# A change to a kernel

A Trainium2 kernel in raw Bass. Each change is traced through the code before it is run; then its result is given, and at the end why.

## The inputs

The reference program's inputs, by name, type and shape:

~~~text
x: float32 [2, 2048, 512]
cond_512: float32 [2, 256]
itok_BxS_0_999: int32 [2, 2048]
itok_BxS_0_4: int32 [2, 2048]
cond_64: float32 [2, 64]
fside_Bx32_0: float32 [2, 32]
mask_BxS_ik0: int32 [2, 2048]
L0_cond_weight: float32 [512, 512]
L0_cond_bias: float32 [512]
L0_cond_affine_w: float32 [512, 256]
L0_cond_affine_b: float32 [512]
L0_attn_alpha: float32 [1, 1, 512]
L0_attn_fc_w: float32 [512, 512]
L0_attn_fc_b: float32 [512]
L0_attn_fc_r_w: float32 [512, 512]
L0_attn_fc_r_b: float32 [512]
L0_attn_fc_i_w: float32 [512, 512]
L0_attn_fc_i_b: float32 [512]
L0_attn_fc_gate_w: float32 [512, 512]
L0_attn_fc_gate_b: float32 [512]
L0_attn_norm_w: float32 [512]
L0_attn_norm2_w: float32 [512]
L0_attn_mlp_gate_w: float32 [1536, 512]
L0_attn_mlp_gate_b: float32 [1536]
L0_attn_mlp_fc_w: float32 [1536, 512]
L0_attn_mlp_fc_b: float32 [1536]
L0_attn_out_w: float32 [512, 1536]
L0_attn_out_b: float32 [512]
L0_cond2_pw_g: float32 [500, 512]
L0_cond2_pw_b: float32 [500, 512]
L0_cond2_cp_g: float32 [5, 512]
L0_cond2_cp_b: float32 [5, 512]
L0_cond2_tm_g: float32 [5, 512]
L0_cond2_tm_b: float32 [5, 512]
L0_cond2_ms_g: float32 [3, 512]
L0_cond2_ms_b: float32 [3, 512]
L0_cond2_mem_W1: float32 [256, 512]
L0_cond2_mem_b1: float32 [512]
L0_cond2_mem_W2: float32 [512, 512]
L0_cond2_mem_b2: float32 [512]
L0_cond2_mem_g: float32 [512]
L0_cond2_mem_be: float32 [512]
L0_cond2_noi_W1: float32 [64, 512]
L0_cond2_noi_b1: float32 [512]
L0_cond2_noi_W2: float32 [512, 512]
L0_cond2_noi_b2: float32 [512]
L0_cond2_noi_g: float32 [512]
L0_cond2_noi_be: float32 [512]
L0_cond2_res_W1: float32 [32, 512]
L0_cond2_res_b1: float32 [512]
L0_cond2_res_W2: float32 [512, 512]
L0_cond2_res_b2: float32 [512]
L0_cond2_res_g: float32 [512]
L0_cond2_res_be: float32 [512]
L0_cond2_int_W1: float32 [3072, 512]
L0_cond2_int_b1: float32 [512]
L0_cond2_int_W2: float32 [512, 512]
L0_cond2_int_b2: float32 [512]
L0_cond2_int_g: float32 [512]
L0_cond2_int_be: float32 [512]
L0_cond2_aw: float32 [6]
L0_ffn_rhs: float32 [512, 512]
~~~

## The kernel

This version passes the check below. Parts that the changes do not touch are left out, as marked.

~~~python
import concourse.bass as bass
from concourse import mybir
from contextlib import ExitStack
F32 = mybir.dt.float32
F32R = mybir.dt.float32r
BF16 = mybir.dt.bfloat16
I32 = mybir.dt.int32
ALU = mybir.AluOpType
ACT = mybir.ActivationFunctionType
AX = mybir.AxisListType
RMAX = bass.bass_isa.ReduceOp.max
P = 128
D = 512
KT = D // P
# ... lines 15 to 17 left out
NB = TOK // BT
# ... lines 19 to 88 left out
def attention_half(nc, block, following, ps, vec, v, ident, ones, eps6, ins, xT, hs2_d):
    sems = []
    mem = ExitStack()
    with mem:
# ... lines 93 to 97 left out
        with nc.sbuf_tensor("attn_stage", [P, 5, 2, KT, D], F32) as stage:
            raw = stage[:, :, 1]
        cw = sb("cond_w", [P, 2, KT, D], F32R)
        gw = sb("gate_w", [P, 4, 2, KT, D], F32R)
        xin = sb("xin", [P, KT, BT])
        xr = sb("x_parts", [P, 2, KT, BT], F32R)
        y = sb("y", [P, 2, KT, BT])
        hr = sb("h_parts", [P, 2, 2, KT, BT], F32R)
        hf = sb("h_full", [P, KT, BT])
        rstd = sb("rstd1", [P, BT])
        tr = sb("tanh_r", [P, BT])
        ti = sb("tanh_i", [P, 2, BT])
        a = sb("decay", [P, KT, BT])
        a2 = sb("decay_sq", [P, KT, BT])
        u = sb("u", [P, KT, BT])
        so = sb("scan_out", [P, KT, BT])
        gl = sb("gelu_out", [P, 2, BT])
        tab = sb("block_tab", [P, NB, 2 * KT])
        cur = sb("cur_tab", [P, 2, 2 * KT])
        keep = sb("keep", [P, NB])
        carry = sb("carry", [P, KT, 1])
        small = sb("small", [P, 96])
        half_b = sb("half_b", [P, 2 * KT])
        aff = y[:, 1, 0:2, :]
        condT = small[:, 0:4]
        sty = small[:, 4:12].rearrange("p (k b) -> p k b", b=BATCH)
        sty2 = small[:, 12:20].rearrange("p (k b) -> p k b", b=BATCH)
        dem = small[:, 20:28].rearrange("p (k b) -> p k b", b=BATCH)
        mhalf = small[:, 28:36]
        c4 = small[:, 36:40]
        sp_t = [small[:, 40 + 4 * i:44 + 4 * i] for i in range(4)]
        quarter = small[:, 60:61]
        wsq = hf
        s_small, s_wsq = [sem(f"small_loaded{n}") for n in range(4)], sem("cond_w_squared")
        s_vec, s_cond, s_aff, s_ident = s_small
        s_sty_ps, s_dem_ps, s_dem_in, s_dem = sem("style_ps"), sem("demod_ps"), sem("demod_in"), sem("demod_done")
        s_dch, s_sp, s_tab, s_c4 = sem("setup_dve_chain"), sem("softplus_act"), sem("tab_done"), sem("decay_rate")
        s_abs, s_sty, s_sty2 = sem("alpha_abs"), sem("style_done"), sem("style_squared")
        names = ["cond_wT", "fc_wT", "fc_r_wT", "fc_i_wT", "fc_gate_wT"]
        parts = [cw] + [gw[:, n] for n in range(4)]
        w_loaded = [sem(f"w1_loaded{n}") for n in range(5)]
        w_high, w_low = sem("w1_high"), sem("w1_low")
        def w_scale(n, k):
            return v("norm_w", k) if n else 1.0
        x_loaded, x_high, x_low = sem("x_loaded"), sem("x_high"), sem("x_low")
        y_ps, y_evac, y_clip, y_sq = sem("y_ps"), sem("y_evac"), sem("y_clipped"), sem("y_squared")
        cur_done = sem("cur_tab_done")
        sq_add, ms_ps, rms, rinv = sem("sq_added"), sem("mean_sq_ps"), sem("rms_done"), sem("rstd_done")
        h_full, h_high, h_low = sem("h_full_done"), sem("h_high"), sem("h_low")
        hs_ps, r_ps, i_ps, g_ps = sem("hs_ps"), sem("r_ps"), sem("i_ps"), sem("gate_ps")
        r_evac, i_evac, a_exp, a_min = sem("r_evac"), sem("i_evac"), sem("decay_exp"), sem("decay_min")
        i_one, a_sq, u_done, q_done = sem("i_plus_one"), sem("decay_squared"), sem("u_done"), sem("q_done")
        s_done, carry_s, scanned, g_evac = sem("s_done"), sem("carry_done"), sem("scanned"), sem("gate_evac")
        og_done, hs2_done, hs2_stored = sem("og_done"), sem("hs2_done"), sem("hs2_stored")
        C, HS, R, I = ps[0:2], ps[2:4], ps[4:6], ps[6:8]
        G = [R[0], I[0], R[1], I[1]]
        YB = [[C[0], C[1], HS[0], HS[1]], [C[0], C[1], C[0], C[1]]]
# ... lines 155 to 161 stand in the diff
                if not (isinstance(b, int) and b == 0):
                    sp.wait_ge(x_low, KT * b)
                sp.dma_start(xin[:], xT[:, :, bass.ts(b, BT)]).then_inc(x_loaded, 16)
            early, run = mlp["sync"](sp)
            def body(b, q, nxt, nxt2):
                if nxt2:
                    load(b + 2)
                if not nxt:
                    early()
                sp.wait_ge(hs2_done, KT * (b + 1))
                sp.dma_start(hs2_d[:, :, bass.ts(b, BT)], u[:]).then_inc(hs2_stored, 16)
            def load_weights(n):
                sp.dma_start(raw[:, n], ins[names[n]].rearrange("(k p) o -> p k o", p=P)).then_inc(w_loaded[n], 16)
            def prepare():
                sp.dma_start(vec[:], ins["vec"]).then_inc(s_vec, 16)
                sp.dma_start(condT, ins["condT"]).then_inc(s_cond, 16)
                sp.dma_start(aff, ins["affT"].rearrange("(k p) o -> p k o", p=P)).then_inc(s_aff, 16)
                load(0)
                load_weights(1)
                load(1)
                load_weights(2)
                load_weights(3)
                load_weights(4)
                sp.dma_start(ident[:], ins["ident"]).then_inc(s_ident, 16)
                sp.wait_ge(s_ident, 16)
            two_ahead(sp, prepare, body)
            run()
        @block.tensor
        def _(pe):
            early, run = mlp["tensor"](pe)
            def project_early(b, m):
                for k in range(KT):
                    if m == 0:
                        if b == 0:
                            pe.wait_ge(w_low, k + 1)
                        pe.wait_ge(x_high, KT * b + k + 1)
                        pe.wait_ge(x_low, KT * b + k + 1)
                    for n, (s, t) in enumerate(PASSES):
                        i = pe.matmul(YB[b][m][:], cw[:, s, k, m * P:(m + 1) * P], XP[b][:, t, k, :],
                                      start=k == 0 and n == 0, stop=k == KT - 1 and n == 2)
                i.then_inc(y_ps, 1)
            def project(b):
                pe.wait_ge(x_high, KT * (b + 1))
                pe.wait_ge(x_low, KT * (b + 1))
                for m in range(KT):
                    pe.wait_ge(y_evac, KT * b + max(m - 1, 0))
                    if m == 0:
                        pe.wait_ge(rms, b)
                    for k in range(KT):
                        for n, (s, t) in enumerate(PASSES):
                            i = pe.matmul(C[m % 2][:], cw[:, s, k, m * P:(m + 1) * P], xr[:, t, k, :],
                                          start=k == 0 and n == 0, stop=k == KT - 1 and n == 2)
                    i.then_inc(y_ps, 1)
            def mean_square(b, dst=C[0]):
                pe.wait_ge(sq_add, 3 * (b + 1))
                pe.matmul(dst[:], ones[:], hf[:, 0, :], start=True, stop=True).then_inc(ms_ps, 1)
            def product(q, bank, w, m, done, first=False):
                for k in range(KT):
                    if first:
                        pe.wait_ge(h_high, k + 1)
                        pe.wait_ge(h_low, k + 1)
                    for n, (s, t) in enumerate(PASSES):
                        i = pe.matmul(bank[:], gw[:, w, s, k, m * P:(m + 1) * P], hr[:, q, t, k, :],
                                      start=k == 0 and n == 0, stop=k == KT - 1 and n == 2)
                i.then_inc(done, 1)
            def gates(b, q, m):
                if m == 0:
                    if isinstance(b, int) and b == 0:
                        pe.wait_ge(rms, 1)
                        pe.wait_ge(y_evac, KT)
                        pe.wait_ge(w_low, KT * 2)
                    else:
                        pe.wait_ge(h_high, KT * (b + 1))
                        pe.wait_ge(h_low, KT * (b + 1))
                pe.wait_ge(u_done, KT * b + max(m - 1, 0))
                product(q, HS[m % 2], 0, m, hs_ps, isinstance(b, int) and b == 0 and m == 0)
                early = isinstance(b, int) and b == 0 and m == 0
                if m < 2:
                    pe.wait_ge(g_evac, KT * b)
                else:
                    pe.wait_ge(r_evac, KT * b + m - 1)
                if early:
                    pe.wait_ge(w_low, KT * 3)
                product(q, R[m % 2], 1, m, r_ps)
                if m >= 2:
                    pe.wait_ge(i_evac, KT * b + m - 1)
                if early:
                    pe.wait_ge(w_low, KT * 4)
                product(q, I[m % 2], 2, m, i_ps)
            def body(b, q, nxt, nxt2):
                if nxt and not (isinstance(b, int) and b == 0):
                    project(b + 1)
                gates(b, q, 0)
# ... lines 255 to 261 stand in the diff
                    pe.wait_ge(w_low, KT * 5)
                for m in range(KT):
                    pe.wait_ge((r_evac, i_evac)[m % 2], KT * b + 3 + m // 2)
                    product(q, G[m], 3, m, g_ps)
            def prepare():
                pe.wait_ge(s_cond, 16)
                pe.wait_ge(s_aff, 16)
                for m in range(KT):
                    for k in range(2):
                        i = pe.matmul(I[0][:, 2 * m:2 * m + 2], aff[:, k, m * P:(m + 1) * P],
                                      condT[:, 2 * k:2 * k + 2], start=k == 0, stop=k == 1)
                i.then_inc(s_sty_ps, 1)
                pe.wait_ge(s_wsq, KT)
                pe.wait_ge(s_sty2, 1)
                for m in range(KT):
                    for k in range(KT):
                        i = pe.matmul(I[1][:, 2 * m:2 * m + 2], wsq[:, k, m * P:(m + 1) * P],
                                      sty2[:, k, :], start=k == 0, stop=k == KT - 1)
                i.then_inc(s_dem_ps, 1)
                for m in range(KT):
                    project_early(0, m)
                for m in range(KT):
                    if m < 2:
                        pe.wait_ge(y_evac, m + 1)
                    else:
                        pe.wait_ge(y_evac, KT + m - 1)
                    project_early(1, m)
                    if m == 0:
                        mean_square(0, MS0)
            two_ahead(pe, prepare, body)
            run()
        @block.scalar
        def _(act):
            early, run = mlp["scalar"](act)
            def x_parts(b, q):
                act.wait_ge(x_loaded, 16 * (b + 1))
                act.wait_ge(cur_done, b - 1)
                act.wait_ge(y_ps, KT * b)
                for k in range(KT):
                    act.activation(xr[:, 0, k, :], xin[:, k, :], ACT.Copy,
                                   scale=cur[:, q, k:k + 1]).then_inc(x_high, 1)
            def y_tile(b, q, m):
                if not (isinstance(b, int) and b < 2):
                    act.wait_ge(hs2_done, KT * (b - 2) + m + 1)
                act.wait_ge(y_ps, KT * b + m + 1)
                act.activation(y[:, q, m, :], C[m % 2][:], ACT.Identity, scale=cur[:, q, KT + m:KT + m + 1],
                               bias=v("cond_bias", m)).then_inc(y_evac, 1)
            def squares(b, q):
                act.wait_ge(h_high, KT * b)
                act.wait_ge(h_low, KT * b)
                for m in range(KT):
                    act.wait_ge(y_clip, KT * b + m + 1)
                    act.activation(hf[:, m, :], y[:, q, m, :], ACT.Square).then_inc(y_sq, 1)
            def root(b):
                act.wait_ge(ms_ps, b + 1)
                act.wait_ge(h_full, KT * b)
                act.activation(rstd[:], C[0][:], ACT.Sqrt, bias=eps6).then_inc(rms, 1)
            def h_parts(b, q):
                if not (isinstance(b, int) and b < 2):
                    act.wait_ge(g_ps, KT * (b - 1))
                for k in range(KT):
                    act.wait_ge(h_full, KT * b + k + 1)
                    act.activation(hr[:, q, 0, k, :], hf[:, k, :], ACT.Copy).then_inc(h_high, 1)
            def decay(b, q, m):
                act.wait_ge(r_ps, KT * b + m + 1)
                if not (isinstance(b, int) and b == 0 and m == 0):
                    act.wait_ge(a_exp, KT * b + m)
                act.activation(tr[:], R[m % 2][:], ACT.Tanh, scale=0.5, bias=half_b[:, m:m + 1]).then_inc(r_evac, 1)
                act.wait_ge(i_ps, KT * b + m + 1)
                act.wait_ge(u_done, KT * b + max(m - 1, 0))
                act.activation(ti[:, m % 2, :], I[m % 2][:], ACT.Tanh, scale=0.5,
                               bias=half_b[:, KT + m:KT + m + 1]).then_inc(i_evac, 1)
                act.wait_ge(r_evac, KT * b + m + 1)
                act.wait_ge(scanned, KT * b)
                act.activation(a[:, m, :], tr[:], ACT.Exp, scale=c4[:, m:m + 1],
                               bias=c4[:, m:m + 1]).then_inc(a_exp, 1)
            def body(b, q, nxt, nxt2):
                if nxt:
                    if isinstance(b, int) and b == 0:
                        y_early(1, 2)
                        y_early(1, 3)
                    else:
                        for m in range(KT):
                            y_tile(b + 1, 1 - q, m)
                    squares(b + 1, 1 - q)
                if nxt2:
                    x_parts(b + 2, q)
                decay(b, q, 0)
                if nxt:
                    root(b + 1)
                else:
                    early(0)
                decay(b, q, 1)
                if nxt:
                    h_parts(b + 1, 1 - q)
                else:
                    early(1)
                decay(b, q, 2)
                if not nxt:
                    early(2)
                decay(b, q, 3)
                if not nxt:
                    early(3)
                for m in range(KT):
# ... lines 366 to 371 stand in the diff
                    act.activation(gl[:, m % 2, :], G[m][:], ACT.Gelu, bias=v("gate_b", m)).then_inc(g_evac, 1)
            def split_high(n, ks=range(KT)):
                act.wait_ge(w_loaded[n], 16)
                for k in ks:
                    act.activation(parts[n][:, 0, k], raw[:, n, k], ACT.Copy, scale=w_scale(n, k)).then_inc(w_high, 1)
            def x_early(b):
                act.wait_ge(x_loaded, 16 * (b + 1))
                act.wait_ge(s_sty, BATCH)
                for k in range(KT):
                    act.activation(XP[b][:, 0, k, :], xin[:, k, :], ACT.Copy, scale=sty[:, k, 0:1]).then_inc(x_high, 1)
            def y_early(b, m):
                act.wait_ge(y_ps, KT * b + m + 1)
                act.activation(y[:, b, m, :], YB[b][m][:], ACT.Identity, scale=dem[:, m, 0:1],
                               bias=v("cond_bias", m)).then_inc(y_evac, 1)
            def square_early(m):
                act.wait_ge(y_clip, m + 1)
                act.activation(hf[:, m, :], y[:, 0, m, :], ACT.Square).then_inc(y_sq, 1)
            def prepare():
                act.dma_start(raw[:, 0], ins[names[0]].rearrange("(k p) o -> p k o", p=P)).then_inc(w_loaded[0], 16)
                act.wait_ge(s_abs, 1)
                act.activation(sp_t[1], sp_t[0], ACT.Exp, scale=-1.0).then_inc(s_sp, 1)
                act.wait_ge(s_sp, 1)
                act.activation(sp_t[2], sp_t[1], ACT.Ln, bias=1.0).then_inc(s_sp, 1)
                act.wait_ge(w_loaded[0], 16)
                for k in range(KT):
                    act.activation(wsq[:, k], raw[:, 0, k], ACT.Square).then_inc(s_wsq, 1)
                split_high(0)
                x_early(0)
                split_high(1)
                act.wait_ge(s_dem, 1)
                act.wait_ge(s_dem_ps, 1)
                y_early(0, 0)
                x_early(1)
                y_early(0, 1)
                split_high(2, range(0, 2))
                y_early(0, 2)
                square_early(0)
                square_early(1)
                y_early(0, 3)
                square_early(2)
                square_early(3)
                split_high(2, range(2, KT))
                y_early(1, 0)
                act.wait_ge(ms_ps, 1)
                act.activation(rstd[:], MS0[:], ACT.Sqrt, bias=eps6).then_inc(rms, 1)
                y_early(1, 1)
                split_high(3)
                h_parts(0, 0)
                split_high(4)
                act.wait_ge(s_c4, 2)
            two_ahead(act, prepare, body)
            run()
        @block.gpsimd
        def _(pool):
            def body(b, q, nxt, nxt2):
                for m in range(KT):
                    pool.wait_ge(a_min, KT * b + m + 1)
                    pool.wait_ge(s_done, KT * b)
                    pool.tensor_tensor(a2[:, m, :], a[:, m, :], a[:, m, :], ALU.mult).then_inc(a_sq, 1)
                for m in range(KT):
                    pool.wait_ge(og_done, KT * b + m + 1)
                    pool.tensor_tensor(u[:, m, :], u[:, m, :], y[:, q, m, :], ALU.add).then_inc(hs2_done, 1)
# ... lines 434 to 439 left out
        def _(dve):
            early, run = mlp["vector"](dve)
# ... lines 442 to 466 left out
            def normalise(b, q):
                dve.wait_ge(rms, b + 1)
                dve.reciprocal(rstd[:], rstd[:]).then_inc(rinv, 1)
                dve.wait_ge(rinv, b + 1)
                for k in range(KT):
                    dve.tensor_tensor(hf[:, k, :], y[:, q, k, :], rstd[:], ALU.mult).then_inc(h_full, 1)
                for k in range(KT):
                    dve.wait_ge(h_high, KT * b + k + 1)
                    dve.tensor_tensor(hr[:, q, 1, k, :], hf[:, k, :], hr[:, q, 0, k, :].bitcast(F32),
                                      ALU.subtract).then_inc(h_low, 1)
            def tile(b, q, m):
# ... lines 478 to 481 left out
                if m == 0:
                    dve.wait_ge(hs2_stored, 16 * b)
                dve.scalar_tensor_tensor(out=u[:, m, :], in0=HS[m % 2][:], scalar=v("fc_b", m),
                                         in1=ti[:, m % 2, :], op0=ALU.add, op1=ALU.mult).then_inc(u_done, 1)
                dve.wait_ge(a_exp, KT * b + m + 1)
                dve.tensor_scalar(a[:, m, :], a[:, m, :], 1.0, None, ALU.min).then_inc(a_min, 1)
            def body(b, q, nxt, nxt2):
# ... lines 489 to 497 left out
                if nxt:
                    normalise(b + 1, 1 - q)
                else:
                    early(0)
                for m in range(1, KT):
                    tile(b, q, m)
                    if not nxt:
                        early(m)
# ... lines 506 to 508 left out
                for m in range(KT):
                    dve.wait_ge(q_done, KT * b + m + 1)
                    dve.wait_ge(u_done, KT * b + m + 1)
                    dve.tensor_tensor(u[:, m, :], u[:, m, :], a2[:, m, :], ALU.mult).then_inc(s_done, 1)
                for m in range(KT):
# ... lines 514 to 516 left out
                    dve.wait_ge(og_done, KT * b)
                    dve.tensor_tensor_scan(so[:, m, :], a[:, m, :], u[:, m, :], carry[:, m, :],
                                           ALU.mult, ALU.add).then_inc(scanned, 1)
                for m in range(KT):
                    dve.wait_ge(scanned, KT * b + m + 1)
                    dve.wait_ge(g_evac, KT * b + m + 1)
                    dve.tensor_tensor(u[:, m, :], so[:, m, :], gl[:, m % 2, :], ALU.mult).then_inc(og_done, 1)
# ... lines 524 to 531 left out
            def prepare():
# ... lines 533 to 578 left out
                normalise(0, 0)
# ... lines 580 to 584 left out
def mlp_half(nc, at, sems, att, ps, vec, v, ident, ones, eps6, ins, x_nat, hs2_d, x1_d, out_v):
# ... lines 586 to 613 left out
    g_ps, f_ps, g_evac, p_full = sem("mlp_gate_ps"), sem("mlp_fc_ps"), sem("gelu2_done"), sem("p_full_done")
# ... lines 615 to 623 left out
    last_of = {"gate": g_ps, "fc": f_ps, "out": o_ps, "tokens": t_ps, "x1": r1, "hs2": r2, "stored": x_stored,
               "product": p_full, "gelu": g_evac, "h_full": h_full, "h_high": h_high, "h_low": h_low, "mean": ms_ps}
# ... lines 626 to 632 left out
    def sync_program(sp):
# ... lines 634 to 639 left out
        def early():
            sp.wait_ge(att["h_high"], KT * NB)
            sp.wait_ge(att["h_low"], KT * NB)
            load(0, 0)
            sp.wait_ge(att["projected"], KT * NB)
            load_weights(0)
            load_weights(1)
            for done in ("hs", "r", "i"):
                sp.wait_ge(att[done], KT * NB)
            for n in (2, 3, 4):
                load_weights(n)
            sp.wait_ge(att["gates"], KT * NB)
            for n in (5, 6):
                load_weights(n)
        def first():
            load(1, 1)
            sp.wait_ge(att["stored"], 16 * NB)
# ... lines 657 to 672 left out
        return early, run
    def tensor_program(pe):
        last_early, ready, tokens, last_run = ffn["tensor"](pe, last_of, FB)
        def mean_square(b, bank):
            pe.wait_ge(sq_add, 3 * (b + 1))
            pe.matmul(bank[:], ones[:], hf[:, 0, :], start=True, stop=True).then_inc(ms_ps, 1)
        def wait_weights(b, n):
            if isinstance(b, int) and b == 0:
                pe.wait_ge(w_low, KT * (n + 1))
        def product(b, bank, w, j, done):
            if j % KT == 0:
                wait_weights(b, 3 * (j // KT) + w)
            for k in range(KT):
                if j == 0 and w == 0:
                    pe.wait_ge(h_high, KT * b + k + 1)
                    pe.wait_ge(h_low, KT * b + k + 1)
                for n, (s, t) in enumerate(PASSES):
                    i = pe.matmul(bank[:], (gw, fw)[w][j // KT][:, s, k, (j % KT) * P:(j % KT + 1) * P], hr[:, t, k, :],
                                  start=k == 0 and n == 0, stop=k == KT - 1 and n == 2)
            i.then_inc(done, 1)
        def project_out(b, prev, j):
            if j % KT == 0:
                wait_weights(b, 3 * (j // KT) + 2)
            pe.wait_ge(p_high, FT * b + j + 1)
            pe.wait_ge(p_low, FT * b + j + 1)
            if j == 0 and prev:
                pe.wait_ge(r1, TT * b)
            if j == 0 and not prev:
                pe.wait_ge(att["gelu"], KT * NB)
            for t in range(TT):
                for n, (s, w) in enumerate(PASSES):
                    i = pe.matmul(A[t][:], pr[:, j % 2, s, t * P:(t + 1) * P], ow[j // KT][:, w, j % KT, :],
                                  start=j == 0 and n == 0, stop=j == FT - 1 and n == 2)
            i.then_inc(o_ps, 1)
        def to_tokens(b, q, t):
            if t == 0:
                pe.wait_ge(zb_done, KT * (b + 1))
            if t < 2:
                pe.wait_ge(g_evac, FT * b + t + 5)
            elif t == 2:
                pe.wait_ge(g_evac, FT * b + FT - 1)
            else:
                pe.wait_ge(p_full, FT * b + FT - 1)
            for k in range(KT):
                i = pe.transpose(T[t][:, k * P:(k + 1) * P], z[q][:, k, t * P:(t + 1) * P], ident[:])
            i.then_inc(t_ps, 1)
        def body(b, q, prev, nxt):
            for j in range(FT):
                if prev and j == 0:
                    pe.wait_ge(r2, TT * b)
                if j >= 2:
                    pe.wait_ge(g_evac, FT * b + j - 1)
                if j - 2 in T_AT:
                    pe.wait_ge(r2, TT * b + T_AT[j - 2] + 1)
                product(b, G[j % 2], 0, j, g_ps)
                if j >= 2:
                    pe.wait_ge(p_full, FT * b + j - 1)
                elif prev:
                    pe.wait_ge(p_full, FT * b)
                if nxt and j == MS:
                    pe.wait_ge(rms, b + 2)
                if not nxt:
                    ready(j)
                product(b, FB[j % 2], 1, j, f_ps)
                if nxt and j == MS - 1:
                    pe.wait_ge(p_full, FT * b + MS - 1)
                    mean_square(b + 1, FB[0])
                if j in T_AT:
                    to_tokens(b, q, T_AT[j])
                if not nxt:
                    pe.wait_ge(p_full, LAST + j)
                    last_early(j)
                if j >= 1:
                    project_out(b, prev, j - 1)
            for t in range(2, TT):
                if not nxt:
                    ready(FT)
                to_tokens(b, q, t)
            if not nxt:
                tokens()
            project_out(b, prev, FT - 1)
        def early():
            mean_square(0, MS0)
        def first():
            pe.wait_ge(rms, 1)
        def run():
            blocks(pe, first, body)
            last_run()
        return early, run
    def scalar_program(act):
        last_early, last_run = ffn["scalar"](act, last_of, FB)
        def split_high(n):
            _, raw, high, _, scaled = chunks[n]
            act.wait_ge(w_loaded[n], 16)
            for k in range(KT):
                act.activation(high[:, k], raw[:, k], ACT.Copy, scale=v("norm2_w", k) if scaled else 1.0)\
                   .then_inc(w_high, 1)
        def squares(b, q):
            act.wait_ge(z_loaded[q], 16 * half_count(b))
            if not (isinstance(b, int) and b == 0):
                act.wait_ge(h_high, KT * b)
                act.wait_ge(h_low, KT * b)
            for k in range(KT):
                act.activation(hf[:, k, :], z[q][:, k, :], ACT.Square).then_inc(sq_done, 1)
        def root(b):
            act.wait_ge(ms_ps, b + 1)
            if not (isinstance(b, int) and b == 0):
                act.wait_ge(h_full, KT * b)
            act.activation(rstd[:], (MS0 if isinstance(b, int) and b == 0 else FB[0])[:], ACT.Sqrt, bias=eps6).then_inc(rms, 1)
        def h_parts(b):
            if not (isinstance(b, int) and b == 0):
                act.wait_ge(f_ps, FT * b)
            for k in range(KT):
                act.wait_ge(h_full, KT * b + k + 1)
                act.activation(hr[:, 0, k, :], hf[:, k, :], ACT.Copy).then_inc(h_high, 1)
        def body(b, q, prev, nxt):
            for j in range(FT):
                act.wait_ge(g_ps, FT * b + j + 1)
                if prev or j:
                    act.wait_ge(p_full, FT * b + j)
                act.activation(gg[:], G[j % 2][:], ACT.Gelu, bias=v("mlp_gate_b", j)).then_inc(g_evac, 1)
                act.wait_ge(p_full, FT * b + j + 1)
                if prev or j > 1:
                    act.wait_ge(o_ps, FT * b + max(j - 1, 0))
                act.activation(pr[:, j % 2, 0, :], pf[:], ACT.Copy).then_inc(p_high, 1)
                if not prev and NEXT + j < len(chunks):
                    split_high(NEXT + j)
                if nxt and j == SQ:
                    squares(b + 1, 1 - q)
                if nxt and j == MS - 1:
                    root(b + 1)
                if not nxt:
                    last_early(j)
            if nxt:
                h_parts(b + 1)
        def early(m):
# ... lines 809 to 825 stand in the diff
        return early, run
    def gpsimd_program(pool):
        pool.wait_ge(x_loaded, 16)
        pool.wait_ge(o_ps, 1)
        pool.wait_ge(g_evac, 1)
        pool.wait_ge(p_full, 1)
        pool.sem_clear(range(attention_sems[0], attention_sems[-1] + 1)).then_inc(cleared, 1)
        ffn["gpsimd"](pool, last_of)
    def vector_program(dve):
        last_early, fronts, last_run = ffn["vector"](dve, last_of, FB)
        def split_low(n):
            _, raw, high, low, scaled = chunks[n]
            for k in range(KT):
                dve.wait_ge(w_high, KT * n + k + 1)
                dve.scalar_tensor_tensor(out=low[:, k], in0=raw[:, k], scalar=v("norm2_w", k) if scaled else 1.0,
                                         in1=high[:, k].bitcast(F32), op0=ALU.mult, op1=ALU.subtract)\
                   .then_inc(w_low, 1)
        def add_squares(b):
            dve.wait_ge(sq_done, KT * (b + 1))
            dve.tensor_tensor(hf[:, 0, :], hf[:, 0, :], hf[:, 1, :], ALU.add).then_inc(sq_add, 1)
            dve.tensor_tensor(hf[:, 2, :], hf[:, 2, :], hf[:, 3, :], ALU.add).then_inc(sq_add, 1)
            dve.wait_ge(sq_add, 3 * b + 2)
            dve.tensor_tensor(hf[:, 0, :], hf[:, 0, :], hf[:, 2, :], ALU.add).then_inc(sq_add, 1)
        def normalise(b, q):
            dve.wait_ge(rms, b + 1)
            dve.reciprocal(rstd[:], rstd[:]).then_inc(rinv, 1)
            dve.wait_ge(rinv, b + 1)
            for k in range(KT):
                dve.tensor_tensor(hf[:, k, :], z[q][:, k, :], rstd[:], ALU.mult).then_inc(h_full, 1)
            for k in range(KT):
                dve.tensor_scalar(z[q][:, k, :], z[q][:, k, :], v("out_b", k), None, ALU.add).then_inc(zb_done, 1)
        def h_low_part(b):
            for k in range(KT):
                dve.wait_ge(h_high, KT * b + k + 1)
                dve.tensor_tensor(hr[:, 1, k, :], hf[:, k, :], hr[:, 0, k, :].bitcast(F32),
                                  ALU.subtract).then_inc(h_low, 1)
        def add_hs2(b, t):
            if t == 0:
                dve.wait_ge(x_loaded, 16 * (b + 1))
            dve.wait_ge(t_ps, TT * b + t + 1)
            dve.tensor_tensor(xt[:, t, :], T[t][:], xt[:, t, :], ALU.add).then_inc(r2, 1)
        def body(b, q, prev, nxt):
            for j in range(FT):
                dve.wait_ge(g_evac, FT * b + j + 1)
                dve.wait_ge(f_ps, FT * b + j + 1)
                if prev or j:
                    dve.wait_ge(p_low, FT * b + j)
                dve.scalar_tensor_tensor(out=pf[:], in0=FB[j % 2][:], scalar=v("mlp_fc_b", j), in1=gg[:],
                                         op0=ALU.add, op1=ALU.mult).then_inc(p_full, 1)
                dve.wait_ge(p_high, FT * b + j + 1)
                dve.tensor_tensor(pr[:, j % 2, 1, :], pf[:], pr[:, j % 2, 0, :].bitcast(F32),
                                  ALU.subtract).then_inc(p_low, 1)
                if not prev and NEXT + j < len(chunks):
                    split_low(NEXT + j)
                if nxt and j == SQ + 1:
                    add_squares(b + 1)
                if nxt and j == MS - 1:
                    normalise(b + 1, 1 - q)
                if j in T_AT:
                    add_hs2(b, T_AT[j])
                if not nxt:
                    last_early(j)
            for t in range(2, TT):
                add_hs2(b, t)
            if nxt:
                h_low_part(b + 1)
            else:
                fronts()
            dve.wait_ge(o_ps, FT * (b + 1))
            for t in range(TT):
# ... lines 896 to 912 stand in the diff
        return early, run
    return {"sync": sync_program, "tensor": tensor_program, "scalar": scalar_program, "gpsimd": gpsimd_program,
            "vector": vector_program}
def conditioned_ffn(nc, at, cleared, ps, vec, v, ident, ins, x1_d, out_v):
    def sem(name):
        return nc.alloc_semaphore(name)
    used = [RSTD_AT]
    def small(name, shape, dt=F32):
        size = 2 if dt == BF16 else 4
        for n in shape[1:]:
            size *= n
        used[0] += (size + 31) // 32 * 32
        assert used[0] <= RSTD_AT + 2 * KB
        return at(name, shape, used[0] - (size + 31) // 32 * 32, dt)
    GROUP = 32
    W1_AT = (G1, G0, F0, F1)
    w1 = [at(f"int_w1_{n}", [P, 2, KT, D], w, F32R) for n, w in enumerate(W1_AT)]
    w2 = at("int_w2", [P, 2, KT, D], O2, F32R)
    tables = at("gain_tables", [P, 3, D], HR_AT, F32R)
    bias_t = at("bias_table", [P, D], HR_AT + 6 * KB, F32R)
    oh = at("one_hot", [P, BT], HR_AT + 8 * KB, F32R)
    ids = at("ids", [P, BT], HR_AT + 10 * KB, I32)
    tT = at("transposed", [P, 2, BT], HR_AT + 12 * KB)
    tf = at("operand_full", [P, 2, BT], GG_AT)
    op = at("operand_parts", [P, 4, 2, BT], G2, F32R)
    zr = at("hidden_parts", [P, 2, KT, BT], F2, F32R)
    rq = at("rhs_q", [P, KT, D], XT_AT, BF16)
    qb = at("q_tile", [P, 2, D], XT_AT + 4 * KB, BF16)
    qT = at("q_transposed", [P, 2, KT, P], XT_AT + 6 * KB, BF16)
    rows = at("int_rows", [P, 3, D], Z1)
    rsc = at("rhs_scale", [P, D], Z1 + 6 * KB)
    x1t = at("x1_tiles", [P, TT, D], Z0)
    xh = [at("xhat0", [P, TT, D], O1), at("xhat1", [P, TT, D], PR_AT)]
    hn = at("h_norm", [P, TT, D], O1 + HALF)
    gb = at("pw_rows", [P, 2, 2 * D], HF_AT)
    ut = at("u_tiles", [P, TT, D], O0)
    xres = at("x1_residual", [P, 2, D], O0 + HALF)
    rowid = small("rowid_sb", [P, 3])
    id_all = small("id_pw_sb", [P, TOK // P], I32)
    mh4 = small("minus_half", [P, 8])
    idx = small("idx_now", [P, TT], I32)
    fence = small("fence", [P, 4])
    st = small("stats", [P, 3, TT, 6])
    mv = small("mean_var", [P, 3, TT, 2])
    sT = small("states_sb", [P, KT, GROUP])
    sel = small("group_sum", [P, GROUP])
    peak = small("rhs_peak", [P, KT])
    aw = small("aw_sb", [P, 6])
    wm = small("mix", [P, 6])
    tmp = small("prep_small", [P, 24])
    hidin = small("cond_hidden_in", [P, 3, KT, BATCH])
    c_st = small("cond_stats", [P, 8])
    c_mv = small("cond_mean_var", [P, 4])
    rstd = small("rstds", [P, 3, TT])
    sc = small("token_scale", [P, 3, TT])
    shift = small("mean_shift", [P, 3, TT])
    identb = at("ident_bf16", [P, P], SMALL_AT, BF16)
    W1_K, W1_ROW = [2, 1, 1], [0, 2, 3]
# ... lines 971 to 993 left out
    names = ["x1_loaded", "ids_loaded", "oh_done", "idx_now_done", "tx_ps", "th_ps", "tt_ps", "gather_ps",
             "op_high", "op_low", "prod", "t_evac", "qt_ps", "qt_evac", "ff_ps", "ff_evac", "z_ps", "z_tile", "z_full",
             "z_high", "z_low", "u_ps", "u_evac", "u_st", "u_ag", "u_ve", "u_rs", "u_norm", "u_gain", "u_bias",
             "amax_done", "scale_done", "inv_done", "q_mul", "q_clip", "q_cast", "added", "x_st", "x_ag", "x_ve",
             "x_rs", "xh_done", "h_gain", "h_bias", "h_st", "h_ag", "h_ve", "h_rs", "hn_done", "ids_set", "x_fence", "h_fence", "u_fence", "g_fence"]
    S = {n: sem("f_" + n) for n in names}
    gathered = (sem("f_gathered0"), sem("f_gathered1"))
    res_loaded = (sem("f_res_loaded0"), sem("f_res_loaded1"))
    stored = [sem(f"f_stored{t}") for t in range(TT)]
# ... lines 1003 to 1070 left out
    def sync_program(sp, mlp):
# ... lines 1072 to 1080 left out
        def tail(b):
            def residual(t):
                if t >= 2:
                    sp.wait_ge(S["added"], TT * (b - 1) + t - 1)
# ... lines 1085 to 1087 left out
            for t in range(TT):
                sp.wait_ge(S["added"], TT * (b - 1) + t + 1)
                sp.dma_start(tile_of(out_v, TT * (b - 1) + t), ut[:, t]).then_inc(stored[t], 16)
# ... lines 1091 to 1101 left out
        def early():
            sp.wait_ge(cleared, 1)
            sp.wait_ge(mlp["h_full"], KT * NB)
            sp.wait_ge(mlp["mean"], NB)
            for name, dst in (("aw", aw[:]), ("rowid", rowid[:]), ("id_pw", id_all[:])):
                sp.dma_start(dst, ins[name]).then_inc(ld["small"], 16)
            sp.wait_ge(setup, SETUP["states"])
            sp.dma_start(sT[:, :, 0:BATCH], ins["states"].rearrange("p (k b) -> p k b", b=BATCH))\
              .then_inc(ld["mw1"], 16)
            sp.wait_ge(mlp["tokens"], TT * (NB - 1))
            load(0)
            sp.wait_ge(mlp["gate"], LASTJ + KT)
            sp.wait_ge(mlp["fc"], LASTJ + KT)
            for i in range(3):
                sp.dma_start(mw1[:, W1_ROW[i]:W1_ROW[i] + W1_K[i]],
                             ins[f"W1_{i}"].rearrange("(k p) o -> p k o", p=P)).then_inc(ld["mw1"], 16)
            for i in range(3):
                sp.dma_start(mw2[i][:], ins[f"W2_{i}"].rearrange("(k p) o -> p k o", p=P)).then_inc(ld["mw2"], 16)
            sp.wait_ge(mlp["out"], LASTJ + KT)
            sp.dma_start(b16[:], ins["b16"]).then_inc(ld["c_rows"], 16)
            for n in range(3):
                sp.dma_start(c_rows[n][0:3 * BATCH], ins["cond_rows"][:, n]).then_inc(ld["c_rows"], 16)
            sp.wait_ge(vec_ps, 1)
            load_slot(0)
            load_slot(1)
            sp.wait_ge(mlp["gate"], LASTJ + 2 * KT)
            sp.wait_ge(mlp["fc"], LASTJ + 2 * KT)
            for j in (2, 3, 4, 5):
                load_slot(j)
            sp.wait_ge(mlp["fc"], LASTJ + 3 * KT)
            for n, name in enumerate(("cp16", "tm16", "ms16")):
                sp.dma_start(tab_raw[:, n, :], ins[name]).then_inc(ld["tables"], 16)
            sp.wait_ge(S["ids_set"], 1)
            load_ids(0)
# ... lines 1136 to 1138 left out
        def prepare():
# ... lines 1140 to 1145 left out
            sp.wait_ge(mlp["stored"], 16 * NB)
        def run():
            blocks(sp, prepare, body, tail)
            for t in range(TT):
                sp.wait_ge(stored[t], 16 * NB)
        return early, run
    def tensor_program(pe, mlp, FB):
# ... lines 1153 to 1304 left out
        def early(j):
# ... lines 1306 to 1374 left out
        def tokens():
            pe.wait_ge(mlp["gelu"], FT * NB)
            pe.wait_ge(mlp["product"], FT * NB)
# ... lines 1378 to 1383 left out
        return early, ready, tokens, run
    def scalar_program(act, mlp, FB):
# ... lines 1386 to 1453 left out
        def body(b, q, prev, nxt):
            for s in range(NS):
# ... lines 1456 to 1469 left out
                if not prev and s == 1:
                    act.wait_ge(wx_done, KT)
                    split_high(2)
# ... lines 1473 to 1491 left out
        def split_high(i):
            slot, n = SLOT[i]
            act.wait_ge(ld[f"slot{slot}"], 16)
            act.activation(w1[n][:, 0], raw[slot][:], ACT.Copy, scale=wm[:, slot:slot + 1]).then_inc(w_hi, 1)
        def early(j):
            bank = FB[(j + 1) % 2]
            if j == 2:
                act.wait_ge(cleared, 1)
                act.wait_ge(soft, 2)
                act.activation(tmp[:, 0:6], tmp[:, 0:6], ACT.Exp, accum_out=tmp[:, 6:7]).then_inc(exps, 1)
            elif j == 4:
                act.wait_ge(hid_ps, 1)
                act.wait_ge(mlp["out"], LASTJ + KT)
                act.activation(hid_rows[0:3 * GROUP, :], bank[0:3 * GROUP, :], ACT.Copy).then_inc(hrow, 1)
            elif j == 5:
                act.wait_ge(hid_in, BATCH)
                act.wait_ge(b16_done, 1)
                for i in range(3):
                    act.activation(hid[:, i, :, BATCH * i:BATCH * (i + 1)], hidin[:, i], ACT.Silu).then_inc(hid_done, 1)
            elif j == 6:
                act.wait_ge(vec_ps, 1)
                act.activation(part_rows[:], bank[:], ACT.Copy).then_inc(vrow, 1)
            elif j == 8:
                act.wait_ge(soft, 4)
                split_high(0)
            elif j == 9:
                act.wait_ge(mlp["out"], LASTJ + 2 * KT)
                x_centre(0, 0)
                act.wait_ge(cst_ps, 1)
                act.activation(hid_rows[:], bank[:], ACT.Copy).then_inc(brow, 1)
            elif j == 10:
                split_high(1)
                act.wait_ge(tb_ps, 1)
                act.activation(part_rows[:], bank[:], ACT.Copy).then_inc(brow, 1)
            elif j == 11:
                act.wait_ge(brow_ps, 1)
                act.activation(hid_rows[0:GROUP], bank[0:GROUP, :], ACT.Copy).then_inc(brow, 1)
                for k in range(KT):
                    act.wait_ge(wx_done, k + 1)
                    act.activation(w1[0][:, 0, k], wx[:, k], ACT.Copy).then_inc(wx_hi, 1)
# ... lines 1532 to 1541 left out
        return early, run
    def gpsimd_program(pool, mlp):
# ... lines 1544 to 1578 left out
        def tail_add(b):
            for t in range(TT):
                pool.wait_ge(S["ff_evac"], TT * b + t + 1)
                pool.wait_ge(res_loaded[t % 2], 16 * (2 * b + t // 2 + 1))
                pool.tensor_tensor(ut[:, t, :], ut[:, t, :], xres[:, t % 2, :], ALU.add).then_inc(S["added"], 1)
# ... lines 1584 to 1610 left out
    def vector_program(dve, mlp, FB):
# ... lines 1612 to 1670 left out
        def take_u(b):
            if isinstance(b, int) and b == 0:
                dve.wait_ge(ld["rows"], 16)
            for t in range(TT):
                dve.wait_ge(S["u_ps"], TT * b + t + 1)
                if not (isinstance(b, int) and b == 0):
                    dve.wait_ge(stored[t], 16 * b)
# ... lines 1678 to 1736 left out
        def early(j):
# ... lines 1738 to 1836 left out
        def quantise_rhs(part):
# ... lines 1838 to 1858 left out
            if part == 3:
                dve.wait_ge(mlp["stored"], 16 * NB)
# ... lines 1861 to 1871 left out
        def last(b):
# ... lines 1873 to 1877 left out
            for t in range(TT + LAG):
# ... lines 1879 to 1881 left out
                if t >= LAG:
# ... lines 1883 to 1886 left out
                    dve.tensor_tensor(ut[:, r, :], ut[:, r, :], xres[:, r % 2, :], ALU.add).then_inc(S["added"], 1)
        def run():
            blocks(dve, prepare, body, last)
        return early, fronts, run
# ... lines 1891 to 1953 left out
~~~

## The check

Each version is built for the chip and then run in the instruction-level simulator with its race detector on. The run must end, and the outputs must be finite and agree with the reference within bounds. A version can fail by a data race, a semaphore race, a deadlock, NaN or inf, wrong values, a read of memory that it has not written, or a refusal by the build. The simulator fills memory that was never written with NaN and refuses most reads of bytes that still belong to an earlier tile.

## Change 1, to the kernel above

~~~diff
--- before.py
+++ after.py
@@ -155,7 +155,8 @@
         MS0 = R[0]
         XP = [xr, hr[:, 1]]
         mlp = following(sems, {"projected": y_ps, "h_high": h_high, "h_low": h_low, "hs": hs_ps, "r": r_ps, "i": i_ps,
-                               "gates": g_ps, "added": hs2_done, "stored": hs2_stored, "gelu": g_evac})
+                               "gates": g_ps, "added": hs2_done, "stored": hs2_stored, "gelu": g_evac,
+                               "product": og_done})
         @block.sync
         def _(sp):
             def load(b):
@@ -255,7 +256,7 @@
                 if nxt:
                     mean_square(b + 1)
                 for m in range(1, KT):
-                    if not nxt and m == 3:
+                    if not nxt and m == 2:
                         early()
                     gates(b, q, m)
                 if isinstance(b, int) and b == 0:
@@ -366,6 +367,8 @@
                     act.wait_ge(a_sq, KT * b + m + 1)
                     act.activation(a2[:, m, :], a2[:, m, :], ACT.Sqrt, scale=-0.25,
                                    bias=quarter).then_inc(q_done, 1)
+                if not nxt:
+                    early(4)
                 for m in range(KT):
                     act.wait_ge(g_ps, KT * b + m + 1)
                     act.wait_ge(og_done, KT * b + max(m - 1, 0))
@@ -809,17 +812,16 @@
             if m == 0:
                 act.wait_ge(att["projected"], KT * NB)
                 squares(0, 0)
+                split_high(0)
             elif m == 1:
-                split_high(0)
-            elif m == 2:
                 root(0)
                 split_high(1)
-            elif m == 3:
+            elif m == 2:
                 h_parts(0)
+            elif m == 4:
+                split_high(2)
         def first():
-            act.wait_ge(att["added"], KT * NB)
-            split_high(2)
-            act.wait_ge(att["stored"], 16 * NB)
+            act.wait_ge(att["product"], KT * NB)
         def run():
             blocks(act, first, body)
             last_run()
@@ -896,17 +898,16 @@
                 dve.wait_ge(r2, TT * b + t + 1)
                 dve.tensor_tensor(xt[:, t, :], A[t][:], xt[:, t, :], ALU.add).then_inc(r1, 1)
         def early(m):
-            if m == 1:
+            if m == 0:
                 add_squares(0)
+            elif m == 1:
                 split_low(0)
+                normalise(0, 0)
             elif m == 2:
-                normalise(0, 0)
                 split_low(1)
-            elif m == 3:
                 h_low_part(0)
         def first():
             split_low(2)
-            dve.wait_ge(att["stored"], 16 * NB)
         def run():
             blocks(dve, first, body)
             last_run()
~~~

### Trace

1. The hunks in order.
 - Hunk 1 publishes `og_done` to the MLP half as "product".
 - Hunk 2 moves the PE's `early()` (`mean_square(0, MS0)`) from before `gates(3)` to before `gates(2)` in the last attention block.
 - Hunk 3 adds `early(4)` on ACT, after the `q_done` loop and before the GELU loop.
 - Hunk 4 shifts ACT's early work: `split_high(0)` goes to m=0, `root(0)` and `split_high(1)` to m=1, `h_parts(0)` to m=2, `split_high(2)` to m=4. `first()` drops the `added` and `stored` waits and waits on `product` instead.
 - Hunk 5 shifts DVE's early work: `add_squares(0)` goes to m=0, `split_low(0)` and `normalise` to m=1, `split_low(1)` and `h_low_part(0)` to m=2. `first()` drops its wait on `stored`.

2. Hunk 1. `following` receives one more dictionary entry. The count `KT * NB` matches one `og_done` per tile per block. The name is written on DVE by `.then_inc(og_done, 1)`, so the wait can be met.

3. Hunk 2: can the chain deadlock? In the last block (base 4b):
 - ACT runs `decay(0)`, then `squares` and `split_high(0)`. These need `projected` and the SP loads, and SP's `early` waits on the attention `h_high`, `h_low` and `projected`, all finished by then.
 - DVE runs tile 0, then `add_squares(0)`, which needs ACT's `squares`.
 - PE runs `gates(0)` and `gates(1)`, then `mean_square` on `sq_add >= 3`.
 - ACT runs `decay(1)`, fed by `gates(1)` before the mean square, then `root(0)` on `ms_ps`.
 - DVE runs tile 1, then `split_low(0)`, then `normalise` on `rms`.
 - ACT runs `decay(2)`, then `h_parts(0)` on `h_full`.
 - DVE runs tile 2, then `split_low(1)`, then `h_low_part` on `h_high`.
 Each link points backward, so there is no cycle.

4. Hunk 3: can `split_high(2)` block the GELU loop for ever? It waits on `w_loaded[2]`. SP issues that load after "hs", "r" and "i" reach `KT * NB`, which `gates(3)` delivers. `gates(3)` needs only evacuations of earlier tiles. SP's `early()` precedes its wait on `hs2_done`. No cycle here either.

5. Hunk 4's destinations. `split_high(0)` writes a chunk whose load waits on `projected`; chunk 2's load waits for `gw` products 0 to 2. The MLP placement lines are left out, so overlaps of `gg`, `pr`, `pf`, `xt` and `hr` with `u`, `y` or other attention buffers cannot be settled. The removed `added` and `stored` waits did cover Pool's `u`/`y` reads and the SP store; the `product` wait covers DVE's final multiplies, but not Pool's adds or the SP store of the last block. This stays open and the verdict does not rest on it.

6. Hunk 5: what did the old place of `h_low_part(0)` guarantee? In the old order DVE ran `tile(3)`, which reads `in0=HS[m % 2][:]` = `HS[1]` = `ps[3]` and increments `u_done`. It then ran `early(3)`, where `h_low` was incremented. The MLP's first PE product waits `pe.wait_ge(h_low, KT * b + k + 1)` at j=0, w=0. Its completion therefore implied that DVE had finished reading `HS[1]`. In the new order `h_low_part(0)` runs in `early(2)`, before `tile(3)`. The wait now covers the `HS[0]` read of `tile(2)` and no longer the `HS[1]` read of `tile(3)`.

7. Does the MLP write `HS[1]` that early? The bank lists are in omitted lines, but the printed waits fix them.
 - `A[t]` takes four banks (`TT` tiles accumulating across all j), and before its first write `project_out` waits `att["gelu"]`.
 - `G[j % 2]` and `FB[j % 2]` are two banks each, in use while `A` accumulates, so they are the other four of eight.
 - Neither `G` nor `FB` has a GELU wait at j=0 or j=1, yet attention's GELU reads `R` and `I` (`G = [R[0], I[0], R[1], I[1]]`).
 - Had `G` or `FB` included an `R` or `I` bank, the passing code would have overwritten it with no GELU wait. So `A` is `R` and `I`, and the MLP's `G` and `FB` are `C` and `HS`.
 - `root` reads `MS0` for block 0 and `FB[0]` later, which agrees with `FB` still being occupied during attention.
 Whichever list holds it, `ps[3]` is written by j=1 at the latest.

8. Could another wait order PE behind `tile(3)`? PE's waits from there on:
 - `gates(3)`: `u_done >= 4b+2`, tiles 0 and 1 only.
 - The gate products: `r_evac` and `i_evac` up to 4b+4. ACT's `decay(3)` increments these after waiting `u_done >= 4b+2`; DVE consumes that same `ti` afterwards, so this precedes the `HS[1]` read rather than following it.
 - `first()`: `rms >= 1`, set in ACT's `early(1)`.
 - j=0 product: `w_low >= 4`, `h_high` and `h_low` up to 4, all from at or before `early(2)`.
 - FB product: `w_low >= 8`, from `split_low(1)`, also in `early(2)`.
 - j=1: neither `j >= 2` nor `prev` holds on the first trip, so there is no `g_evac`, `p_full` or `r2` wait. `project_out(0)` with its GELU wait comes after both j=1 products.
 Nothing carries the last `u_done` to PE. `tile(2)` is closed, since it precedes `h_low` on DVE; `tile(3)` is not.

9. The gate products take time, so DVE will often have read the bank already. That is timing, not a dependency. The Trainium skill's PSUM page says a TensorE write and a VectorE read in one bank and quadrant at the same time collide, that hardware does not arbitrate, and that access must be semaphore-guarded by bank. The guard was `h_low` coming after `tile(3)`.

10. Semaphore clear: Pool clears attention's semaphores after `g_evac >= 1` and `p_full >= 1`. ACT's new `product` wait precedes its first GELU, so it is behind that fence. DVE has no remaining late attention wait in `first()`. No earlier fault shows here.

11. Weighing. No deadlock was found, and no new operand form appears. The dropped `stored` waits remain unresolved behind omitted lines. The fault that follows from printed lines is `h_low_part(0)` moving ahead of `tile(3)`: PE's j=1 MLP product into `ps[3]` is then unordered with DVE's read of `HS[1]`. The forecast is that the race detector reports a data race on that PSUM bank.

Verdict before the run: it fails with a data race (chance of passing: 10 in 100).

### Result

The version failed with a data race.

~~~text
PsumBankConflict: PSUM bank conflict (core 0): PE WRITE(bank3) and the earlier DVE READ(bank3) both use PSUM bank 3, partitions 0-31, and nothing orders them: the earlier instruction is DVE instruction #426 and engine PE is only synchronized with DVE instructions through #424.
Prior Instruction I-9887 : DVE TensorScalarPtr wait:S[hs_ps]>=32 out=[dt.float32@u_set+1536:[[2048, 128], [1, 512]]] in=[dt.float32@bank3_set:[[512, 128], [1, 512]], dt.float32@vec_sb_set+15:[[116, 128], [1, 1]], dt.float32@tanh_i_set+512:[[1024, 128], [1, 512]]] op0=AluOpType.add reverse0=False op1=AluOpType.mult reverse1=False apply_transpose=False is_tensor_scalar_addr=False is_scalar_tensor_tensor=True is_tensor_tensor_scan=False negate_second_output=False  update:S[u_done]++1
Current Instruction I-2254 :  PE Matmult out=[dt.float32@bank3_set:[[512, 128], [1, 512]]] in=[dt.float32r@h2_parts_62_set:[[4096, 128], [1, 512]], dt.float32r@mlp_fc_w0_53_set+128:[[4096, 128], [1, 128]]] start_tensor_calc=True stop_tensor_calc=False tile_size=(128, 128) tile_position=(0, 0) 
~~~

## Trying a fix

Steps 6 to 8 found it: bank3 is `HS[1]`, DVE #426 is the read in `tile(3)`, and PE, ordered only through DVE #424, starts the j=1 fc product. The guard belongs in `early(3)`: there `h_low`, which PE already awaits, follows that read.

~~~diff
--- before.py
+++ after.py
@@ -906,4 +906,5 @@
             elif m == 2:
                 split_low(1)
+            elif m == 3:
                 h_low_part(0)
         def first():
~~~

DVE issues `h_low_part(0)` after `tile(3)`, so PE's existing wait on `h_low` again covers the `HS[1]` read. No count changes, and `tile(3)` needs only work that PE has issued before, so no cycle arises. The remaining risk is the dropped `added` and `stored` waits: if MLP buffers overlap `u` or `y`, a second race could show. The placement lines are left out, so a pass is likely but not sure. Chance of passing: 70 in 100.

The patched version passed the check.

The run confirms that nothing flagged remains in the simulator; the patched version was not run on a chip. The patch cures the fault, restoring the original place of `h_low_part(0)`. It gives up that hunk's earlier `h_low`, so PE's j=0 products wait for `tile(3)` too, though only the j=1 write needs it. The forecast's "needs only work that PE has issued before" is false: `tile(3)` also waits for `a_exp` from ACT, and lines 478 to 481 of `tile` are left out. The conclusion stands: `decay(3)`, which raises that count, does not wait for `h_low_part(0)`, and the patched run ended.

## Why change 1 failed

Accesses of two engines to the same quadrant of a PSUM bank must be ordered; here PE may write the bank only when its waits, directly or through other engines, imply that DVE's earlier read is finished. The rule is in the race report, which names two unordered accesses. Before the change, DVE's program order put the `h_low` increments behind `tile(3)`, so a wait meant for the operand also guarded the bank. The changed version was not run on a chip; there, nothing would keep PE's write from coming before or during the read, so it could replace sums that `tile(3)` needs or collide with the read in the bank.

The trace in hindsight. Step 6 decided it, and step 8 finished it. Two details do not match the code, without touching the verdict. Step 1 counts `split_low(0)` and `split_low(1)` among the shifted work, though they stay at m=1 and m=2. Step 8 says that `decay(3)` increments both counts after waiting `u_done >= 4b+2`, though its `r_evac` increment comes before that wait and only `i_evac` follows it.

Step 7 inferred the MLP banks from waits because the lists are left out. The message bears this out for `FB[1]`. Step 8 passed over `MS`, whose value is not printed; the report shows that no wait tied to it orders the j=1 write behind `tile(3)`.

The doubt in step 5 about the dropped `added` and `stored` waits is settled for the simulator only: the patched version still lacks both waits in ACT's `first()` and the `stored` wait in DVE's. Steps 3 and 4, no deadlock, agree with that pass.

To carry over. When a producer step such as `h_low_part(0)` is moved earlier on its engine, list the accesses that it now runs ahead of and that its semaphore used to imply were finished. Then check that each later access on another engine that conflicts with one of them is still ordered after it, directly or through other waits.
